# A change to a kernel

A Trainium2 kernel in Tile for eight cores. Each change is traced through the code before it is run; then its result is given, and at the end why.

## The inputs

From the reference program:

~~~python
kernel_name = 'mk_seq_preln_d1_jaxref_r8_61f6dc'
_drawn_inputs = setup_float32
def setup_float32(seed: int=0):
    np.random.seed(seed)
    _w = jnp.asarray
    def _L0_attn_setup():
        import jax, jax.numpy as jnp
        import numpy as np
        N_HEADS = 16
        HEAD_DIM = 64
        ROPE_THETA = 10000.0
        EPS = 1e-06
        def _rmsnorm(x, w):
            rms = jnp.sqrt(jnp.mean(jnp.square(x), axis=-1, keepdims=True) + EPS)
            return x / rms * w
        def _rope(x, cos, sin):
            x1, x2 = jnp.split(x, 2, axis=-1)
            return jnp.concatenate([x1 * cos - x2 * sin, x1 * sin + x2 * cos], axis=-1)
        key = jax.random.key(0)
        ks = jax.random.split(key, 3)
        B, T, C = (2, 256, 128)
        x = jax.random.normal(ks[0], (B, T, C), dtype=jnp.float32)
        wqkv = jax.random.normal(ks[1], (3 * N_HEADS * HEAD_DIM, C), dtype=jnp.float32) * C ** (-0.5)
        wo = jax.random.normal(ks[2], (C, N_HEADS * HEAD_DIM), dtype=jnp.float32) * (N_HEADS * HEAD_DIM) ** (-0.5)
        q_norm_w = jnp.ones((HEAD_DIM,), dtype=jnp.float32)
        k_norm_w = jnp.ones((HEAD_DIM,), dtype=jnp.float32)
        return {'x': x, 'wqkv': wqkv, 'wo': wo, 'q_norm_w': q_norm_w, 'k_norm_w': k_norm_w}
    _L0_attn_in = _L0_attn_setup()
    def _L0_ffn_setup():
        import math
        import jax, jax.numpy as jnp
        import numpy as np
        NUM_EXPERTS = 16
        TOP_K = 2
        CAPACITY_FACTOR = 1.25
        key = jax.random.key(0)
        k1, k2, k3, k4 = jax.random.split(key, 4)
        d, dff, E = (128, 512, NUM_EXPERTS)
        x = jax.random.normal(k1, (4, 256, d), dtype=jnp.float32)
        router_w = jax.random.normal(k2, (E, d), dtype=jnp.float32) * d ** (-0.5)
        router_b = jnp.zeros((E,), dtype=jnp.float32)
        w1 = jax.random.normal(k3, (E, d, dff), dtype=jnp.float32) * 0.02
        b1 = jnp.zeros((E, dff), dtype=jnp.float32)
        w2 = jax.random.normal(k4, (E, dff, d), dtype=jnp.float32) * 0.02
        b2 = jnp.zeros((E, d), dtype=jnp.float32)
        return {'x': x, 'router_w': router_w, 'router_b': router_b, 'w1': w1, 'b1': b1, 'w2': w2, 'b2': b2}
    _L0_ffn_in = _L0_ffn_setup()
    _d = {'L0_attn_x': _L0_attn_in['x'], 'L0_attn_wqkv': _L0_attn_in['wqkv'], 'L0_attn_wo': _L0_attn_in['wo'], 'L0_attn_q_norm_w': _L0_attn_in['q_norm_w'], 'L0_attn_k_norm_w': _L0_attn_in['k_norm_w'], 'L0_ffn_router_w': _L0_ffn_in['router_w'], 'L0_ffn_router_b': _L0_ffn_in['router_b'], 'L0_ffn_w1': _L0_ffn_in['w1'], 'L0_ffn_b1': _L0_ffn_in['b1'], 'L0_ffn_w2': _L0_ffn_in['w2'], 'L0_ffn_b2': _L0_ffn_in['b2']}
    _x0 = _d['L0_attn_x']
    _d['L0_attn_x'] = jax.random.normal(jax.random.fold_in(jax.random.key(0), 1), (8, 512, 128), dtype=_x0.dtype)
    del _x0
    return _d
def setup_float32(seed=0):
    import zlib
    import numpy as np
    out = dict(_drawn_inputs(seed))
    spreads = {'L0_attn_q_norm_w': (1.0, 0.2),
     'L0_attn_k_norm_w': (1.0, 0.2),
     'L0_ffn_router_b': (0.0, 0.294),
     'L0_ffn_b1': (0.0, 0.455),
     'L0_ffn_b2': (0.0, 0.1)}
    factors = {}
    for name, (base, spread) in spreads.items():
        noise = np.random.default_rng([zlib.crc32(name.encode()), seed]).standard_normal(out[name].shape)
        drawn = base * np.exp(spread * noise) if base else spread * noise
        out[name] = jnp.asarray(drawn.astype(out[name].dtype))
    for name, factor in factors.items():
        out[name] = (out[name] * factor).astype(out[name].dtype)
    return out
def setup_inputs():
    return {k: jnp.asarray(v).astype(jnp.bfloat16) for k, v in setup_float32(0).items()}
~~~

## The kernel

This version passes the check below. Parts that the changes do not touch are left out, as marked.

~~~python
import numpy as np
import ml_dtypes
import concourse.bass as bass
import concourse.tile as tile
from concourse import mybir
BF = mybir.dt.bfloat16
F32 = mybir.dt.float32
I32 = mybir.dt.int32
ALU = mybir.AluOpType
ACTF = mybir.ActivationFunctionType
AX = mybir.AxisListType
T, C, H, D, E, F = 512, 128, 16, 64, 16, 512
NT = T // 128
CAP = 640
LIMIT = 60.0
def input_shard_spec():
    return {"L0_attn_x": (("core_a", "core_b", "hbm"), None, None)}
def _consts():
    p = np.arange(128)
    ident = np.eye(128)
    blk = (p[:, None] // 32 == p[None, :] // 32) / 64.0
    tri = (p[None, :] >= p[:, None]).astype(np.float64)
    su = (p[:, None] < p[None, :]).astype(np.float64)
# ... lines 24 to 33 stand in the diff
    qw, kw = ins["L0_attn_q_norm_w"], ins["L0_attn_k_norm_w"]
    rw, rb = ins["L0_ffn_router_w"], ins["L0_ffn_router_b"]
    w1, b1, w2, b2 = ins["L0_ffn_w1"], ins["L0_ffn_b1"], ins["L0_ffn_w2"], ins["L0_ffn_b2"]
# ... lines 37 to 43 stand in the diff
        cp = st.enter_context(tc.sbuf_pool(name="const", bufs=1))
        wks = ExitStack()
        wk = wks.enter_context(tc.sbuf_pool(name="work", bufs=2))
        st.enter_context(tc.manual_schedule(engines={ET.PE, ET.Activation, ET.DVE, ET.Pool}))
        ps = ExitStack()
        ps_s = ps.enter_context(tc.psum_pool(name="ps_s", bufs=2))
        ps_o = ps.enter_context(tc.psum_pool(name="ps_o", bufs=1))
        ps_m = ps.enter_context(tc.psum_pool(name="ps_m", bufs=2))
        V, S, P, X = nc.vector, nc.scalar, nc.gpsimd, nc.tensor
        zt = cp.tile([128, 512], BF, name="zt")
        V.memset(zt[:], 0.0)
        def warm(n):
            pw = ps_m.tile([128, 512], F32, name="m")
            for _ in range(n):
                X.matmul(pw[:], zt[:, 0:128], zt[:], start=True, stop=True)
        warm(8)
        xs = cp.tile([128, NT, C], BF, name="xs")
        nc.sync.dma_start(out=xs[:], in_=x.rearrange("b (p j) c -> p (b j) c", j=NT))
        wrow = cp.tile([4, 32], BF, name="wrow")
        S.dma_start(out=wrow[0:2, :], in_=qw.rearrange("(h i) -> h i", h=2))
        S.dma_start(out=wrow[2:4, :], in_=kw.rearrange("(h i) -> h i", h=2))
        S.preload_act_table_set("natural_log_exp_and_others")
        cb = cp.tile([128, 648], BF, name="cb")
        nc.sync.dma_start(out=cb[:], in_=cb_d[:, 0:648])
        wqk = cp.tile([128, 4, 2, 2, C], BF, name="wqk")
        def load_qk(g):
            for n in range(2):
                for h in range(2):
                    src = wqkv[1024 * n + 256 * g:1024 * n + 256 * g + 256, :].rearrange("(j h i) c -> h j i c", j=4, h=2)[h]
                    nc.sync.dma_start(out=wqk[:, g, n, h, :], in_=src)
        load_qk(0)
        cs = cp.tile([128, 1024], BF, name="cs")
        nc.sync.dma_start(out=cs[:], in_=cb_d[:, 648:648 + 1024])
        wvs = cp.tile([128, 8, C], BF, name="wvs")
        nc.sync.dma_start(out=wvs[:], in_=wqkv[2048:3072, :].rearrange("(n p) c -> p n c", p=128))
        for g in range(1, 4):
            load_qk(g)
        wosb = cp.tile([128, 8, 128], BF, name="wosb")
# ... lines 82 to 93 stand in the diff
        w2sb = cp.tile([128, E, 4, C], BF, name="w2sb")
        for q in range(4):
            nc.sync.dma_start(out=w1sb[:, 4 * q:4 * q + 4], in_=w1.rearrange("e d f -> d e f")[:, 4 * q:4 * q + 4])
            nc.sync.dma_start(out=w2sb[:, 4 * q:4 * q + 4], in_=w2.rearrange("e (k p) d -> p e k d", p=128)[:, 4 * q:4 * q + 4])
        ident, blk, tri, su, ones = (cb[:, 128 * i:128 * i + 128] for i in range(5))
        cos, sin = cs[:, 0:512], cs[:, 512:1024]
        pid = nc.gpsimd.partition_id()
        rmask = cp.tile([128, 8], F32, name="rmask")
        nc.gpsimd.dma_start(out=rmask[:], in_=rm_d[bass.ds(pid, 1), :].broadcast_to([128, 8]))
        va = cp.tile([128, NT, H, 65], BF, name="va")
        P.memset(va[:, :, :, 64:65], 1.0)
        st6 = wk.tile([128, NT, 6], F32, name="l1st")
        mv = wk.tile([128, NT, 2], F32, name="l1mv")
        rs = wk.tile([128, NT], F32, name="l1rs")
        for t in range(NT):
            V.bn_stats(out=st6[:, t, :], in_=xs[:, t, :])
        for t in range(NT):
            V.bn_aggr(out=mv[:, t, :], in_=st6[:, t, :])
        S.activation(out=rs[:], in_=mv[:, :, 1], func=ACTF.Ln, bias=1e-5)
        S.activation(out=rs[:], in_=rs[:], func=ACTF.Exp, scale=-0.5)
        wexp = cp.tile([4, 4, 32], BF, name="wexp")
        V.tensor_copy(wexp[:], wrow[:].unsqueeze(1).broadcast_to([4, 4, 32]))
        wf = cp.tile([128, 4], F32, name="wf")
        pr = ps_m.tile([128, 4], F32, name="m")
        X.matmul(pr[:], wexp[:].rearrange("k j i -> k (j i)"), ident[0:4, 0:4], start=True, stop=True)
        xn = cp.tile([128, NT, C], BF, name="xn")
        for t in range(NT):
            (V if t < 3 else P).tensor_scalar(out=xn[:, t, :], in0=xs[:, t, :], scalar1=mv[:, t, 0:1], scalar2=rs[:, t:t + 1], op0=ALU.subtract, op1=ALU.mult)
        S.copy(wf[:], pr[:])
        tab = cp.tile([128, 4, 2, 512], BF, name="tab")
        def table(eng, i):
            tr, hf = ((cos, 0), (sin, 1), (sin, 0), (cos, 1))[i]
            for n in range(2):
                eng.tensor_scalar(out=tab[:, i, n, :], in0=tr, scalar1=wf[:, 2 * n + hf:2 * n + hf + 1], scalar2=0.125 if n == 0 else 1.0, op0=ALU.mult, op1=ALU.mult)
        wqT = cp.tile([128, 4, 2, 2, 128], BF, name="wqT")
        def trans_qk(g, evac):
            pw = ps_m.tile([128, 512], BF, name="m")
            for n in range(4):
                X.transpose(pw[:, 128 * n:128 * n + 128], wqk[:, g, n // 2, n % 2, :], ident)
            evac(wqT[:, g].rearrange("c n h m -> c (n h m)"), pw[:])
        xT = cp.tile([128, T], BF, name="xT")
        pt = ps_m.tile([128, 512], BF, name="m")
        for t in range(NT):
            X.transpose(pt[:, 128 * t:128 * t + 128], xn[:, t, :], ident)
        V.tensor_copy(xT[:].rearrange("c (p j) -> c j p", j=NT), pt[:].rearrange("c (j p) -> c j p", j=NT))
        trans_qk(0, S.copy)
        table(P, 1)
        table(V, 0)
        table(V, 2)
        table(V, 3)
        wvT = cp.tile([128, 1024], BF, name="wvT")
        def trans_v(b, evac):
            pw = ps_m.tile([128, 512], BF, name="m")
            for n in range(4):
                X.transpose(pw[:, 128 * n:128 * n + 128], wvs[:, 4 * b + n, :], ident)
            evac(wvT[:, 512 * b:512 * b + 512], pw[:])
        def v_proj(t, b, evac):
            pv = ps_m.tile([128, 512], F32, name="m")
# ... lines 152 to 158 stand in the diff
            for n in range(4):
                X.transpose(pw[:, 128 * n:128 * n + 128], wosb[:, 4 * b + n, :], ident)
            evac(woT[:, 4 * b:4 * b + 4].rearrange("c n e -> c (n e)"), pw[:])
        def trans_small():
            pr = ps_m.tile([128, 16], BF, name="m")
            X.transpose(pr[:], rwsb[:], ident[0:16, 0:16])
            V.tensor_copy(rwT[:], pr[:])
            pr = ps_m.tile([128, 64], BF, name="m")
            X.transpose(pr[:], b1sb[:], ident[0:64, 0:64])
            V.tensor_copy(b1T[:], pr[:])
        oT = cp.tile([128, 8, T], BF, name="oT")
        RAa = cp.tile([128, 4, 2, 512], BF, name="RAa")
        RBa = cp.tile([128, 4, 2, 512], BF, name="RBa")
        offs = [0, 512, 896, 1152]
        G = [dict() for _ in range(4)]
        def proj(g, hf, evq, evk):
            d = G[g]
            qkx = d["qk%d" % hf] = wk.tile([128, 2, 512], BF, name="qk%d" % hf)
            for n, ev in enumerate((evq, evk)):
                pq = ps_m.tile([128, 512], F32, name="m")
                X.matmul(pq[:], wqT[:, g, n, hf, :], xT[:], start=True, stop=True)
                ev(qkx[:, n, :], pq[:])
        def square(g, hf):
            d = G[g]
            sq = d["sq%d" % hf] = wk.tile([128, 2, 512], BF, name="sq%d" % hf)
            V.tensor_mul(sq[:], d["qk%d" % hf][:], d["qk%d" % hf][:])
        def rope(g):
            d = G[g]
            A, B = d["qk0"], d["qk1"]
            d["t"] = ta, tb, td, te = [wk.tile([128, 2, 512], BF, name=nm) for nm in ("ta", "tb", "td", "te")]
            P.tensor_mul(tb[:], B[:], tab[:, 1])
            V.tensor_mul(ta[:], A[:], tab[:, 0])
            V.tensor_mul(td[:], A[:], tab[:, 2])
            V.tensor_mul(te[:], B[:], tab[:, 3])
        def ssq(g, n):
            d = G[g]
            d["p%d" % n] = pss = ps_m.tile([128, 512], F32, name="m")
            for hf in range(2):
                X.matmul(pss[:], blk, d["sq%d" % hf][:, n, :], start=hf == 0, stop=hf == 1)
        def ln(g, n):
            d = G[g]
            if n == 0:
                d["ln"] = wk.tile([128, 2, 512], F32, name="ln")
            S.activation(out=d["ln"][:, n, :], in_=d["p%d" % n][:], func=ACTF.Ln, bias=1e-6)
        def rstd(g):
            d = G[g]
            d["rr"] = wk.tile([128, 2, 512], BF, name="rr")
            S.activation(out=d["rr"][:], in_=d["ln"][:], func=ACTF.Exp, scale=-0.5)
        def fin_a(g):
            d = G[g]
            ta, tb, td, te = d["t"]
            V.tensor_add(td[:], td[:], te[:])
        def fin_b(g, eng):
            ta, tb, td, te = G[g]["t"]
            eng.tensor_sub(ta[:], ta[:], tb[:])
        def fin_c(g):
            d = G[g]
# ... lines 216 to 218 left out
        def scores(g, j):
            d = G[g]
# ... lines 221 to 223 left out
            w = T - 128 * j
            sp = [ps_s.tile([128, 2, 512], F32, name="s") for _ in range(2)]
            for hf, R in enumerate((RBa, RAa)):
                for h in range(4):
                    b = 32 * h
                    X.matmul(sp[h // 2][:, h % 2, 0:w], R[b:b + 32, g, 1, 128 * j:128 * j + 128], R[b:b + 32, g, 0, 128 * j:T], start=hf == 0, stop=hf == 1, tile_position=(b, 0))
            for hp in range(2):
                S.activation(out=pT[:, 2 * hp:2 * hp + 2, offs[j]:offs[j] + w], in_=sp[hp][:, :, 0:w], func=ACTF.Exp)
        def sel(g, j):
            v = G[g]["pT"][:, :, offs[j]:offs[j] + 128]
            P.affine_select(out=v, in_=v, pattern=[[0, 4], [1, 128]], compare_op=ALU.is_ge, fill=0.0, base=0, channel_multiplier=-1)
        def pv(g, i):
            d = G[g]
            if i == 0:
                d["ob"] = wk.tile([128, 4, 4, 64], BF, name="ob")
            if i % 2 == 0:
                d["po"] = ps_o.tile([128, 2, 512], F32, name="o")
# ... lines 241 to 251 left out
        def pvt(g, ip, last=False):
            d = G[g]
            pt = ps_m.tile([128, 2, 256], BF, name="m")
# ... lines 255 to 258 left out
        vc, sc = V.tensor_copy, S.copy
# ... lines 260 to 277 left out
        S.activation(out=d["sq1"][:], in_=d["qk1"][:], func=ACTF.Square)
# ... lines 279 to 295 left out
        def wo_part(lo, hi, px, stop=False):
# ... lines 297 to 300 left out
        V.tensor_reduce(out=am[:], in_=wrow[:], op=ALU.max, axis=AX.X, apply_absolute_value=True)
# ... lines 302 to 306 left out
        V.reduce_max(out=bq[:], in_=amx[:].rearrange("o (n h) -> o n h", n=2), axis=AX.X)
        bd2 = cp.tile([1, 1], F32, name="bd2")
        V.tensor_mul(bd2[:], bq[:, 0:1], bq[:, 1:2])
        flag = cp.tile([1, 1], I32, name="flag")
        V.tensor_scalar(out=flag[:], in0=bd2[:], scalar1=LIMIT / 8.0, scalar2=None, op0=ALU.is_gt)
        px = None
        for g in range(4):
            n, m, p = g + 1, g + 2, g - 1
            scores(g, 0)
            if n < 4:
# ... lines 317 to 321 left out
                fin_b(n, P)
# ... lines 323 to 329 left out
            else:
                v_pair(0, 0, sc)
            if g == 3:
                trans_small()
                unsafe = nc.values_load(flag[:], engines=(ET.PE, ET.Activation, ET.DVE, ET.Pool, ET.SP), min_val=0, max_val=1)
# ... lines 335 to 345 left out
            else:
                v_pair(2, 0, sc)
            if g == 1:
                trans_qk(3, vc)
            scores(g, 2)
            if m < 4:
                proj(m, 0, sc, vc)
# ... lines 353 to 357 left out
            if g == 1:
                trans_v(1, sc)
            if g == 2:
                v_proj(0, 1, sc)
                v_proj(1, 1, vc)
                trans_wo(0, sc)
            if g == 3:
# ... lines 365 to 368 left out
                px = ps_m.tile([128, NT, C], F32, name="m")
# ... lines 370 to 372 left out
            if m < 4:
                proj(m, 1, sc, vc)
                square(m, 1)
            if g == 2:
                v_proj(2, 1, sc)
                v_proj(3, 1, vc)
                trans_wo(1, sc)
            if p >= 0 and g < 3:
                norm(p, 1)
            if g == 3:
                wo_part(4, 6, px)
        pv(3, 2)
        pv(3, 3)
        norm(3, 1)
# ... lines 387 to 393 stand in the diff
        wo_part(6, 8, px, True)
        fks = ExitStack()
        fk = fks.enter_context(tc.sbuf_pool(name="fall", bufs=1))
        with tc.If(unsafe > 0, preferred_fallthrough_block=False):
            fM = fk.tile([128, 896], F32, name="fM")
            P.memset(fM[:], 0.0)
            P.affine_select(out=fM[:], in_=fM[:], pattern=[[-1, 896]], compare_op=ALU.is_ge, fill=-1e30, base=384, channel_multiplier=1)
            with tc.For_i(0, 4, 1) as gi:
                Rg = fk.tile([128, 2, 2, 512], BF, name="fR")
                V.tensor_copy(Rg[:, 0], RAa[:, bass.ds(gi, 1)].rearrange("p g n t -> p (g n) t"))
                V.tensor_copy(Rg[:, 1], RBa[:, bass.ds(gi, 1)].rearrange("p g n t -> p (g n) t"))
                vg = fk.tile([128, NT, 4, 65], BF, name="fv")
                for j in range(NT):
                    V.tensor_copy(vg[:, j], va[:, j, bass.ds(gi * 4, 4), :])
                fob = fk.tile([128, 4, 4, 64], BF, name="ob")
                with tc.For_i(0, 4, 1) as qi:
                    Rq = fk.tile([128, 2, 128], BF, name="fq")
                    V.tensor_copy(Rq[:], Rg[:, :, 0, bass.ds(qi * 128, 128)])
                    for h in range(4):
                        b = 32 * h
                        sp = ps_s.tile([128, 2, 512], F32, name="s")
                        for hf in range(2):
                            X.matmul(sp[:, 0, :], Rq[b:b + 32, hf, :], Rg[b:b + 32, hf, 1, :], start=hf == 0, stop=hf == 1, tile_position=(b, 0))
                        sb = fk.tile([128, 512], F32, name="fs")
                        V.tensor_add(sb[:], sp[:, 0, :], fM[:, bass.ds(384 - qi * 128, 512)])
                        nm = fk.tile([128, 1], F32, name="fm")
                        V.reduce_max(out=nm[:], in_=sb[:], axis=AX.X)
                        V.tensor_scalar(out=nm[:], in0=nm[:], scalar1=-1.0, scalar2=None, op0=ALU.mult)
                        pb_ = fk.tile([128, 512], BF, name="fp")
                        S.activation(out=pb_[:], in_=sb[:], func=ACTF.Exp, bias=nm[:])
                        ptp = ps_o.tile([128, 512], BF, name="o")
                        for j in range(NT):
                            X.transpose(ptp[:, 128 * j:128 * j + 128], pb_[:, 128 * j:128 * j + 128], ident)
                        pts = fk.tile([128, 512], BF, name="ft")
                        V.tensor_copy(pts[:], ptp[:])
                        po = ps_s.tile([128, 2, 512], F32, name="s")
                        for j in range(NT):
                            X.matmul(po[:, 0, 0:65], pts[:, 128 * j:128 * j + 128], vg[:, j, h, :], start=j == 0, stop=j == NT - 1)
                        rd = fk.tile([128, 1], F32, name="frd")
                        V.reciprocal(rd[:], po[:, 0, 64:65])
                        V.tensor_scalar(out=fob[:, bass.ds(qi, 1), h].rearrange("p q d -> p (q d)"), in0=po[:, 0, 0:64], scalar1=rd[:], scalar2=None, op0=ALU.mult)
                for ip in range(2):
                    pt = ps_o.tile([128, 2, 256], BF, name="o")
                    for i in range(2):
                        for n in range(2):
                            X.transpose(pt[:, n, 128 * i:128 * i + 128], fob[:, 2 * ip + i, 2 * n:2 * n + 2, :].rearrange("p h d -> p (h d)"), ident)
                    V.tensor_copy(oT[:, bass.ds(gi * 2, 2), 256 * ip:256 * ip + 256], pt[:])
            wo_part(0, 8, px, True)
        fks.close()
        V.tensor_add(x2[:], px[:], xs[:])
        for t in range(NT):
            V.bn_stats(out=st6[:, t, :], in_=x2[:, t, :])
        for t in range(NT):
            V.bn_aggr(out=mv[:, t, :], in_=st6[:, t, :])
# ... lines 448 to 570 stand in the diff
            inc = cc.remote_dma_broadcast_einops(every[:], ob_[:].rearrange("p t c -> p (t c)"), remote_sem=recv, repeat="R p f -> S p R f")
            cc.wait_inc(recv, inc, acquire=[every[:]])
        ov = out.rearrange("b (p j) c -> p b (j c)", j=NT)
        for r in range(2):
            nc.sync.dma_start(out=ov[:, 4 * r:4 * r + 4], in_=every[:, 4 * r:4 * r + 4])
~~~

## The check

Each version is built for the chip and then run in the instruction-level simulator with its race detector on. The run must end, and the outputs must be finite and agree with the reference within bounds. A version can fail by a data race, a semaphore race, a deadlock, NaN or inf, wrong values, a read of memory that it has not written, or a refusal by the build. The simulator fills memory that was never written with NaN and refuses most reads of bytes that still belong to an earlier tile. Tile gives a tile its slot at its first write; tiles of one tag take their slots in the order in which the code first writes them, while other ready work may be reordered; a deadlock over slots is found when the kernel is built.

## Change 1, to the kernel above

~~~diff
--- before.py
+++ after.py
@@ -24,10 +24,35 @@
     ones = np.ones((128, 128))
     ind = (p[:, None] // 32 == np.arange(4)[None, :]) / 64.0
     pad = np.zeros((128, 4))
+    io = np.broadcast_to(np.repeat(np.where(p < BS, 1.0 + p, -0.5), 4)[None, :], (128, 512))
+    bd = p[:, None] == np.arange(512)[None, :] // 128
     inv = 1.0 / 10000.0 ** (np.arange(0, 64, 2, dtype=np.float32) / 64)
     fr = np.arange(T, dtype=np.float32)[None, :] * inv[p % 32][:, None]
-    allc = np.concatenate([ident, blk, tri, su, ones, ind, pad, np.cos(fr), np.sin(fr)], 1)
+    allc = np.concatenate([ident, blk, tri, su, ones, ind, pad, np.cos(fr), np.sin(fr), io, bd], 1)
     return allc.astype(ml_dtypes.bfloat16)
+ND = 2
+BS = 64
+NI = 2
+NTH = 512 // BS - 1
+NOV = 1024 // (BS + 1)
+BM = ()
+ORDER = (
+    "xlP lgh up.0.3 xlc up.1.3 gu.0.3 up.0.2 lgl lg gu.1.3 up.0.0 max dn.0.0 gu.0.0 dn.0.1 mask lsh up.1.2 dn.1.0 "
+    "gu.0.2 tot pc pre fa dn.1.1 cnt th fav dn.1.2 gu.1.2 up.1.0 pos gA fb up.0.1 gu.1.0 up.1.1 slot fbv slP gu.1.1 "
+    "dn.1.3 dn.0.2 slc:V dn.0.3 do.1:A S.1 S.5 do.0:A G.1 S.11 G.5 xg.1:A S.7 gu.0.1 U.1 xg.5:V G.11 gB.0 ge.1 S.10 "
+    "U.5 xg.11:V G.10 gB.1 U.11 S.13 G.7 xg.10:A gB.2 D.1 S.3 ge.5 U.10 xg.7:V G.13 gB.3 yb.1:V G.3 gB.4 xg.13:V "
+    "ge.11 U.7 xg.3:V gB.5 D.5 S.8 gB.6 G.8 yb.5:V gB.8 ge.7 gB.7 U.13 S.12 acc.0 D.11 xg.8:V G.12 S.4 gTP ge.13 "
+    "xg.12:V D.7 yb.11:V G.4 gTc:V yb.7:V b2 xg.4:A S.6 D.13 ge.10 S.0 gs.1 acc.1 yb.13:V G.6 S.9 gsc.1 xg.6:V gs.2 "
+    "sp.4:V U.4 sp.5:V U.8 sp.6:V ge.4 U.12 sp.7:V D.10 gsc.2 G.9 S.2 G.0 sp.9:V ge.8 U.6 sp.10:V D.4 sp.11:V C.5 "
+    "sp.8:V C.11 xg.9:A xg.0:V U.3 yb.10:A yb.4:V ge.6 gs.0 fbw D.8 gsc.0 fc G.2 sp.2:V ge.12 C.10 sp.0:V D.6 fcv "
+    "C.4 C.7 sp.3:V xg.2:A fd ge.3 sp.1:V yb.6:V U.0 yb.8:V U.9 fdv D.12 ge.0 U.2 D.3 C.6 yb.12:V yb.3:V C.8 ge.9 "
+    "S.14 D.0 S.15 C.3 G.14 yb.0:V ge.2 gs.3 xg.14:V U.14 gsc.3 D.9 sp.13:V ge.14 G.15 sp.12:V D.2 xg.15:V tr.14 "
+    "yb.9:V U.15 yb.2:V sp.14:A tr.15 D.14 sp.15:V ge.15 C.12 C.9 yb.14:V C.13 C.14 C.0 D.15 C.2 yb.15:V C.1 C.15 "
+)
+def _fconsts():
+    p = np.arange(128)
+    thr = np.where(p[:, None] < ND, 1e9, BS * np.arange(1.0, NTH + 1)[None, :])
+    return np.concatenate([thr, np.broadcast_to(np.arange(NOV)[None, :], (128, NOV)), p[:, None], np.where(p < BS, 1.0 + p, -0.5)[:, None]], 1).astype(np.float32)
 def kernel(tc: tile.TileContext, ins: dict, outs: list) -> None:
     nc = tc.nc
     x, wqkv, wo = ins["L0_attn_x"], ins["L0_attn_wqkv"], ins["L0_attn_wo"]
@@ -37,7 +62,7 @@
     out = outs[0]
     cb_d = nc.inline_tensor(_consts(), name="kconst_bf")
     rm_d = nc.inline_tensor(np.tril(np.ones((8, 8), np.float32), -1), name="kconst_rank")
-    idf_d = nc.inline_tensor(np.eye(128, dtype=np.float32), name="kconst_idf")
+    fc_d = nc.inline_tensor(_fconsts(), name="kconst_f32")
     from contextlib import ExitStack
     ET = mybir.EngineType
     with ExitStack() as st:
@@ -82,12 +107,19 @@
         nc.sync.dma_start(out=wosb[:], in_=wo.rearrange("c (n e) -> c n e", e=128))
         b1sb = cp.tile([64, 128], BF, name="b1sb")
         nc.sync.dma_start(out=b1sb[:], in_=b1.rearrange("e (k f) -> (e k) f", f=128))
-        idf = cp.tile([128, 128], F32, name="idf")
-        nc.sync.dma_start(out=idf[:], in_=idf_d[:, :])
+        fc = cp.tile([128, NTH + NOV + 2], F32, name="fc")
+        nc.sync.dma_start(out=fc[:], in_=fc_d[:, :])
+        io = cp.tile([128, 512], BF, name="io")
+        nc.sync.dma_start(out=io[:], in_=cb_d[:, 1672:2184])
+        kbd = cp.tile([4, 512], BF, name="kbd")
+        nc.sync.dma_start(out=kbd[:], in_=cb_d[0:4, 2184:2696])
+        b1r = cp.tile([4, E, 128], BF, name="b1r")
+        nc.sync.dma_start(out=b1r[:], in_=b1.rearrange("e (k f) -> k e f", f=128))
+        thr, iov, icol, ipl = fc[:, 0:NTH], fc[:, NTH:NTH + NOV], fc[:, NTH + NOV:NTH + NOV + 1], fc[:, NTH + NOV + 1:NTH + NOV + 2]
         rwsb = cp.tile([16, C], BF, name="rwsb")
         nc.sync.dma_start(out=rwsb[:], in_=rw[:, :])
-        rbs = cp.tile([1, E], BF, name="rbs")
-        nc.sync.dma_start(out=rbs[:], in_=rb.rearrange("(o e) -> o e", o=1))
+        rbs = cp.tile([128, E], BF, name="rbs")
+        nc.sync.dma_start(out=rbs[:], in_=rb.rearrange("(o e) -> o e", o=1).broadcast_to([128, E]))
         b2sb = cp.tile([16, 128], BF, name="b2sb")
         nc.sync.dma_start(out=b2sb[:], in_=b2[:, :])
         w1sb = cp.tile([128, E, F], BF, name="w1sb")
@@ -152,7 +184,7 @@
             X.matmul(pv[:], xT[:, 128 * t:128 * t + 128], wvT[:, 512 * b:512 * b + 512], start=True, stop=True)
             evac(va[:, t, 8 * b:8 * b + 8, 0:64], pv[:].rearrange("p (h d) -> p h d", d=64))
         woT = cp.tile([128, 8, 128], BF, name="woT")
-        rwT = cp.tile([128, 16], F32, name="rwT")
+        rwT = cp.tile([128, 16], BF, name="rwT")
         b1T = cp.tile([128, 64], F32, name="b1T")
         def trans_wo(b, evac):
             pw = ps_m.tile([128, 512], BF, name="m")
@@ -387,7 +419,6 @@
         pvt(3, 0)
         pvt(3, 1)
         x2 = cp.tile([128, NT, C], F32, name="x2")
-        xn2 = cp.tile([128, NT, C], F32, name="xn2")
         st6 = wk.tile([128, NT, 6], F32, name="l2st")
         mv = wk.tile([128, NT, 2], F32, name="l2mv")
         rs = wk.tile([128, NT], F32, name="l2rs")
@@ -448,123 +479,310 @@
         S.activation(out=rs[:], in_=mv[:, :, 1], func=ACTF.Ln, bias=1e-5)
         S.activation(out=rs[:], in_=rs[:], func=ACTF.Exp, scale=-0.5)
         S.preload_act_table_set("gelu_and_others")
+        warm(7)
+        xc = cp.tile([128, NT, C], F32, name="xc")
+        xh = cp.tile([128, NT, C], BF, name="xh")
+        xl = cp.tile([128, NT, C], BF, name="xl")
+        V.tensor_sub(xc[:], x2[:], mv[:, :, 0:1].broadcast_to([128, NT, C]))
+        rsb = rs[:].unsqueeze(2).broadcast_to([128, NT, C])
+        for u in (0, 2):
+            V.tensor_mul(xh[:, u:u + 2], xc[:, u:u + 2], rsb[:, u:u + 2])
         for t in range(NT):
-            (P if t == 0 else V).tensor_scalar(out=xn2[:, t, :], in0=x2[:, t, :], scalar1=mv[:, t, 0:1], scalar2=rs[:, t:t + 1], op0=ALU.subtract, op1=ALU.mult)
-        x2Tf = cp.tile([128, T], F32, name="x2Tf")
+            V.scalar_tensor_tensor(out=xl[:, t], in0=xc[:, t], scalar=rs[:, t:t + 1], in1=xh[:, t], op0=ALU.mult, op1=ALU.subtract)
         x2T = cp.tile([128, T], BF, name="x2T")
-        pt = ps_m.tile([128, 512], F32, name="m")
-        for t in (1, 2, 3, 0):
-            X.transpose(pt[:, 128 * t:128 * t + 128], xn2[:, t, :], idf[:])
+        pt = ps_m.tile([128, 512], BF, name="m")
+        for t in range(NT):
+            X.transpose(pt[:, 128 * t:128 * t + 128], xh[:, t, :], ident)
         S.copy(x2T[:], pt[:])
-        V.tensor_copy(x2Tf[:], pt[:])
         ps.close()
         wks.close()
         mp = st.enter_context(tc.sbuf_pool(name="moe", bufs=1))
         hp = st.enter_context(tc.sbuf_pool(name="hp", bufs=2))
-        ps_h = st.enter_context(tc.psum_pool(name="ps_h", bufs=4))
-        ps_y = st.enter_context(tc.psum_pool(name="ps_y", bufs=3))
-        ps_r = st.enter_context(tc.psum_pool(name="ps_r", bufs=1))
-        HT = {}
-        def up(e, k):
-            if k == 0:
-                HT[e] = hp.tile([128, 4, T], BF, name="hT")
-            ph = ps_h.tile([128, 512], F32, name="h")
+        ps_h = st.enter_context(tc.psum_pool(name="ps_h", bufs=3))
+        ps_y = st.enter_context(tc.psum_pool(name="ps_y", bufs=2))
+        ps_r = st.enter_context(tc.psum_pool(name="ps_r", bufs=2))
+        ps_c = st.enter_context(tc.psum_pool(name="ps_c", bufs=1))
+        vc, sc = V.tensor_copy, S.copy
+        NM = E - ND
+        NBLK = NM + NI
+        GG = [(a, min(a + 4, NBLK)) for a in range(0, NBLK, 4)]
+        CH = ((0, 3), (3, 6), (6, 10), (10, NM))
+        mt = lambda shape, dt, nm: mp.tile(shape, dt, name=nm)
+        acc, gt = mt([128, NT, C], F32, "acc"), mt([128, NT, E], F32, "gt")
+        HT, HB = mt([128, ND, 4, T], BF, "HT"), mt([128, NBLK, 4, 128], BF, "HB")
+        YD = mt([128, ND, NT, C], F32, "YD")
+        SP = mt([128, NBLK, 128, NT], BF, "SP")
+        GT = mt([128, NBLK, T], BF, "GT")
+        xg, YB = mt([128, NBLK, 128], BF, "xg"), mt([128, NBLK, C], BF, "YB")
+        gs = mt([128, NBLK], F32, "gs")
+        slot = mt([128, E, NT], BF, "slot")
+        slo, gco, bco = mt([128, NI, NT], BF, "slo"), mt([128, NI, NT], BF, "gco"), mt([128, NI, 4], F32, "bco")
+        gtb, gk = mt([128, NT, E], BF, "gtb"), mt([128, NT, E], F32, "gk")
+        xlT, slT, gT = mt([128, T], BF, "xlT"), mt([16, T], BF, "slT"), mt([16, T], BF, "gT")
+        lg, lsh, th = (mt([128, NT, E], F32, n_) for n_ in ("lg", "lsh", "th"))
+        m8, ms = mt([128, NT, 8], F32, "m8"), mt([128, NT], F32, "ms")
+        mask, pre, tot = mt([128, NT, E], BF, "mask"), mt([128, NT, E], BF, "pre"), mt([128, E], BF, "tot")
+        pos, gpos, pm = (mt([128, NT, E], F32, n_) for n_ in ("pos", "gpos", "pm"))
+        den, ks, kr = (mt([128, NT], F32, n_) for n_ in ("den", "ks", "kr"))
+        cnt, off = mt([128, E], F32, "cnt"), mt([128, E], F32, "off")
+        call, cm = mt([128, 8, E], F32, "call"), mt([128, 8, E], F32, "cm")
+        BC = GT
+        sld = tc.dram_tile([E, T], BF, name="sld")
+        eid, base = mt([1, NOV + 1], I32, "eid"), mt([128, NOV], F32, "base")
+        n3, nov = mt([16, NTH], F32, "n3"), mt([16, 1], BF, "nov")
+        os_, ge_ = mt([16, 2], F32, "os_"), mt([16, NOV], F32, "ge_")
+        selT, ef, fb = mt([16, NOV], BF, "selT"), mt([16, 2], BF, "ef"), mt([16, 128], BF, "fb")
+        pcm = ps_c.tile([128, NT, C], F32, name="c")
+        P.memset(pre[:, 0, :], 0.0)
+        krb = kr[:].unsqueeze(2).broadcast_to([128, NT, E])
+        iot = io[:].rearrange("p (s t) -> p s t", t=NT)
+        Z, EV = {}, {}
+        PT, ET_ = NT - 1, lambda w: w.rearrange("p e f -> p (e f)")
+        rt = lambda shape, dt=F32: ps_r.tile(shape, dt, name="r")
+        def copy(eng, out_, in_):
+            (S.copy if eng == "A" else V.tensor_copy)(out_, in_)
+        def f_up(e, k):
+            Z["up", e, k] = ph = ps_h.tile([128, 512], F32, name="h")
             X.matmul(ph[:], w1sb[:, e, 128 * k:128 * k + 128], x2T[:], start=True, stop=True)
-            S.activation(out=HT[e][:, k, :], in_=ph[:], func=ACTF.Gelu, bias=b1T[:, 4 * e + k:4 * e + k + 1])
-        PY = {}
-        def down(e, t):
+        def f_gu(e, k):
+            S.activation(out=HT[:, e, k, :], in_=Z["up", e, k][:], func=ACTF.Gelu, bias=b1T[:, 4 * e + k:4 * e + k + 1])
+        def f_dn(e, t):
             if t == 0:
-                PY[e] = ps_y.tile([128, NT, C], F32, name="y")
+                Z["y", e] = ps_y.tile([128, NT, C], F32, name="y")
             for k in range(4):
-                X.matmul(PY[e][:, t, :], HT[e][:, k, 128 * t:128 * t + 128], w2sb[:, e, k, :], start=k == 0, stop=k == 3)
-        def accum(e):
-            for t in range(NT):
-                V.scalar_tensor_tensor(out=acc[:, t, :], in0=PY[e][:, t, :], scalar=gt[:, t, e:e + 1], in1=acc[:, t, :], op0=ALU.mult, op1=ALU.add)
-        for k in range(4):
-            up(0, k)
-        pl = ps_r.tile([128, NT, E], F32, name="r")
-        for t in range(NT):
-            X.matmul(pl[:, t, :], ones[0:1, :], rbs[:], start=True, stop=False)
-            X.matmul(pl[:, t, :], x2Tf[:, 128 * t:128 * t + 128], rwT[:], start=False, stop=True)
-        lg = mp.tile([128, NT, E], F32, name="lg")
-        V.tensor_copy(lg[:], pl[:])
-        m8 = mp.tile([128, NT, 8], F32, name="m8")
-        for t in range(NT):
-            V.max(out=m8[:, t, :], in_=lg[:, t, :])
-        mask = mp.tile([128, NT, E], BF, name="mask")
-        V.tensor_tensor(out=mask[:], in0=lg[:], in1=m8[:, :, 1:2].broadcast_to([128, NT, E]), op=ALU.is_ge)
-        lsh = mp.tile([128, NT, E], F32, name="lsh")
-        ms = mp.tile([128, NT], F32, name="ms")
-        V.tensor_add(ms[:], m8[:, :, 0], m8[:, :, 1])
-        V.scalar_tensor_tensor(out=lsh[:], in0=ms[:].unsqueeze(2).broadcast_to([128, NT, E]), scalar=-0.5, in1=lg[:], op0=ALU.mult, op1=ALU.add)
-        pos = mp.tile([128, NT, E], F32, name="pos")
-        pm = mp.tile([128, NT, E], F32, name="pm")
-        den = mp.tile([128, NT], F32, name="den")
-        gt = mp.tile([128, NT, E], F32, name="gt")
-        acc = mp.tile([128, NT, C], F32, name="acc")
-        pe_ = mp.tile([128, NT, E], F32, name="pe_")
-        cnt = mp.tile([128, E], F32, name="cnt")
-        call = mp.tile([128, 8, E], F32, name="call")
-        def router_a():
-            S.activation(out=pe_[:], in_=lsh[:], func=ACTF.Tanh)
-            pc = ps_r.tile([128, E], F32, name="r")
-            for t in range(NT):
-                X.matmul(pc[:], ones, mask[:, t, :], start=t == 0, stop=t == NT - 1)
-            V.tensor_copy(cnt[:], pc[:])
+                X.matmul(Z["y", e][:, t, :], HT[:, e, k, 128 * t:128 * t + 128], w2sb[:, e, k, :], start=k == 0, stop=k == 3)
+        def f_do(eng, e):
+            copy(eng, YD[:, e], Z["y", e][:])
+        def f_acc(e):
+            P.tensor_mul(YD[:, e], YD[:, e], gt[:, :, e:e + 1].broadcast_to([128, NT, C]))
+            P.tensor_add(acc[:], YD[:, e], (acc if Z.get("acc") else x2)[:])
+            Z["acc"] = True
+        def f_lgh():
+            Z["pl"] = rt([128, NT, E])
+            for t in range(NT):
+                X.matmul(Z["pl"][:, t, :], x2T[:, 128 * t:128 * t + 128], rwT[:], start=t == 0, stop=False)
+        def f_xlP():
+            Z["xl"] = rt([128, T], BF)
+            for t in range(NT):
+                X.transpose(Z["xl"][:, 128 * t:128 * t + 128], xl[:, t, :], ident)
+        def f_xlc():
+            V.tensor_copy(xlT[:], Z["xl"][:])
+        def f_lgl():
+            for t in range(NT):
+                X.matmul(Z["pl"][:, t, :], xlT[:, 128 * t:128 * t + 128], rwT[:], start=False, stop=t == NT - 1)
+        def f_lg():
+            V.tensor_add(lg[:], Z["pl"][:], rbs[:].unsqueeze(1).broadcast_to([128, NT, E]))
+        def f_max():
+            for t in range(NT):
+                V.max(out=m8[:, t, :], in_=lg[:, t, :])
+        def f_mask():
+            V.tensor_tensor(out=mask[:], in0=lg[:], in1=m8[:, :, 1:2].broadcast_to([128, NT, E]), op=ALU.is_ge)
+            P.tensor_copy(pre[:, 1, :], mask[:, 0, :])
+        def f_tot():
+            with nc.allow_low_precision("counts up to 4"):
+                V.reduce_sum(out=tot[:], in_=mask[:].rearrange("p t e -> p e t"), axis=AX.X)
+        def f_pc():
+            Z["pc"] = rt([128, 2, E])
+            X.matmul(Z["pc"][:, 0, :], su, tot[:], start=True, stop=True)
+            X.matmul(Z["pc"][:, 1, :], ones, tot[:], start=True, stop=True)
+        def f_cnt():
+            V.tensor_copy(cnt[:], Z["pc"][:, 1, :])
             with tc.collective(replica_groups=[list(range(8))], shared_outs=[call[:]], sems=1) as cc:
                 (recv,) = cc.sems
                 inc = cc.remote_dma_broadcast_einops(call[:], cnt[:], remote_sem=recv, repeat="R p f -> S p R f")
                 cc.wait_inc(recv, inc, acquire=[call[:]])
-            pp = ps_r.tile([128, NT, E], F32, name="r")
-            for t in range(NT):
-                for u in range(NT):
-                    X.matmul(pp[:, t, :], su, mask[:, u, :], start=u == 0, stop=t == 0 and u == NT - 1)
-                for u in range(t):
-                    X.matmul(pp[:, t, :], ident, mask[:, u, :], start=False, stop=u == t - 1)
-            V.tensor_copy(pos[:], pp[:])
-            V.scalar_tensor_tensor(out=pm[:], in0=pe_[:], scalar=1.0, in1=mask[:], op0=ALU.add, op1=ALU.mult)
+        def f_pre():
+            V.tensor_add(pre[:, 2, :], mask[:, 0, :], mask[:, 1, :])
+            V.tensor_sub(pre[:, 3, :], tot[:], mask[:, 3, :])
+        def f_pos():
+            V.tensor_tensor(out=pos[:], in0=pre[:], in1=Z["pc"][:, 0:1, :].broadcast_to([128, NT, E]), op=ALU.add)
+        def f_slot():
+            V.scalar_tensor_tensor(out=slot[:].rearrange("p e t -> p t e"), in0=pos[:], scalar=1.0, in1=mask[:], op0=ALU.add, op1=ALU.mult)
+        def f_slP():
+            Z["sl"] = rt([16, T], BF)
+            for t in range(NT):
+                X.transpose(Z["sl"][:, 128 * t:128 * t + 128], slot[:, :, t], ident)
+        def f_slc(eng):
+            copy(eng, slT[:], Z["sl"][:])
+            nc.sync.dma_start(out=sld[:, :], in_=slT[:])
+            for lo, hi in CH:
+                nc.sync.dma_start(out=BC[:, lo:hi], in_=sld[ND + lo:ND + hi, :].unsqueeze(0).broadcast_to([128, hi - lo, T]))
+        def f_lsh():
+            V.tensor_add(ms[:], m8[:, :, 0], m8[:, :, 1])
+            V.scalar_tensor_tensor(out=lsh[:], in0=ms[:].unsqueeze(2).broadcast_to([128, NT, E]), scalar=-0.5, in1=lg[:], op0=ALU.mult, op1=ALU.add)
+        def f_th():
+            S.activation(out=th[:], in_=lsh[:], func=ACTF.Tanh)
+        def f_gA():
+            V.scalar_tensor_tensor(out=pm[:], in0=th[:], scalar=1.0, in1=mask[:], op0=ALU.add, op1=ALU.mult)
             V.reduce_sum(out=den[:], in_=pm[:], axis=AX.X)
-        def router_b():
-            cm = mp.tile([128, 8, E], F32, name="cm")
-            V.tensor_mul(cm[:], call[:], rmask[:].unsqueeze(2).broadcast_to([128, 8, E]))
-            off = mp.tile([128, E], F32, name="off")
-            V.reduce_sum(out=off[:], in_=cm[:].rearrange("p r e -> p e r"), axis=AX.X)
-            V.tensor_add(pos[:], pos[:], off[:].unsqueeze(1).broadcast_to([128, NT, E]))
-            V.scalar_tensor_tensor(out=gt[:], in0=pos[:], scalar=float(CAP), in1=pm[:], op0=ALU.is_lt, op1=ALU.mult)
-            ks = mp.tile([128, NT], F32, name="ks")
-            V.reduce_sum(out=ks[:], in_=gt[:], axis=AX.X)
-            V.scalar_tensor_tensor(out=ks[:], in0=den[:], scalar=1e-9, in1=ks[:], op0=ALU.mult, op1=ALU.add)
-            V.reciprocal(ks[:], ks[:])
-            V.tensor_mul(gt[:], gt[:], ks[:].unsqueeze(2).broadcast_to([128, NT, E]))
-        def router_c():
-            gT = mp.tile([16, T], BF, name="gT")
-            pg = ps_r.tile([16, T], F32, name="r")
-            for t in range(NT):
-                X.transpose(pg[:, 128 * t:128 * t + 128], gt[:, t, :], idf[:])
-            V.tensor_copy(gT[:], pg[:])
-            pb = ps_r.tile([128, NT, C], F32, name="r")
-            for t in range(NT):
-                X.matmul(pb[:, t, :], gT[:, 128 * t:128 * t + 128], b2sb[:], start=True, stop=True)
-            V.tensor_add(acc[:], pb[:], x2[:])
-        for k in range(4):
-            up(1, k)
-        for e in range(E):
-            for t in range(NT):
-                if e and e + 1 < E:
-                    up(e + 1, t)
-                down(e, t)
-            if e == 0:
-                router_a()
-            if e == 2:
-                router_b()
-                router_c()
-                accum(0)
-                accum(1)
-                accum(2)
-            if e > 2:
-                accum(e)
+        GB = [
+            lambda: V.tensor_mul(cm[:], call[:], rmask[:].unsqueeze(2).broadcast_to([128, 8, E])),
+            lambda: V.reduce_sum(out=off[:], in_=cm[:].rearrange("p r e -> p e r"), axis=AX.X),
+            lambda: V.tensor_add(gpos[:], pos[:], off[:].unsqueeze(1).broadcast_to([128, NT, E])),
+            lambda: V.scalar_tensor_tensor(out=gk[:], in0=gpos[:], scalar=float(CAP), in1=pm[:], op0=ALU.is_lt, op1=ALU.mult),
+            lambda: V.reduce_sum(out=ks[:], in_=gk[:], axis=AX.X),
+            lambda: V.scalar_tensor_tensor(out=ks[:], in0=den[:], scalar=1e-9, in1=ks[:], op0=ALU.mult, op1=ALU.add),
+            lambda: V.reciprocal(kr[:], ks[:]),
+            lambda: V.tensor_mul(gtb[:], gk[:], krb),
+            lambda: P.tensor_mul(gt[:], gk[:], krb),
+        ]
+        def f_gB(j):
+            GB[j]()
+        def f_gTP():
+            Z["gT"] = rt([16, T], BF)
+            for t in range(NT):
+                X.transpose(Z["gT"][:, 128 * t:128 * t + 128], gtb[:, t, :], ident)
+        def f_gTc(eng):
+            copy(eng, gT[:], Z["gT"][:])
+        def f_b2():
+            for t in range(NT):
+                X.matmul(pcm[:, t, :], gT[:, 128 * t:128 * t + 128], b2sb[:], start=t == 0, stop=False)
+        def f_fa():
+            Z["fa"] = rt([16, 1])
+            X.matmul(Z["fa"][:], tot[:], ones[:, 0:1], start=True, stop=True)
+        def f_fav():
+            V.tensor_tensor(out=n3[:], in0=Z["fa"][:].broadcast_to([16, NTH]), in1=thr[0:16], op=ALU.is_gt)
+            with nc.allow_low_precision("small counts"):
+                V.reduce_sum(out=nov[:], in_=n3[:], axis=AX.X)
+        def f_fb():
+            Z["fb"] = po = rt([16, 2])
+            X.matmul(po[:, 0:1], su[0:16, 0:16], nov[:], start=True, stop=True)
+            X.matmul(po[:, 1:2], su[0:16, 0:16], nov[:], start=True, stop=False)
+            X.matmul(po[:, 1:2], ident[0:16, 0:16], nov[:], start=False, stop=True)
+        def f_fbv():
+            V.tensor_copy(os_[:], Z["fb"][:])
+            V.tensor_copy(ef[:, 0:1], icol[0:16])
+            V.tensor_scalar(out=ge_[:], in0=iov[0:16], scalar1=os_[:, 0:1], scalar2=None, op0=ALU.is_ge)
+            V.tensor_scalar(out=ef[:, 1:2], in0=os_[:, 0:1], scalar1=-1.0, scalar2=-63.0, op0=ALU.mult, op1=ALU.add)
+        def f_fbw():
+            V.scalar_tensor_tensor(out=selT[:], in0=iov[0:16], scalar=os_[:, 1:2], in1=ge_[:], op0=ALU.is_lt, op1=ALU.mult)
+            V.tensor_copy(fb[:], ef[:, 1:2].broadcast_to([16, 128]))
+        def f_fc():
+            Z["fc"] = po = rt([128, 2, NOV + 1])
+            X.matmul(po[0:1, 0, 0:NOV], ef[:, 0:1], selT[:], start=True, stop=True)
+            X.matmul(po[0:1, 0, NOV:NOV + 1], ones[0:16, 0:1], nov[:], start=True, stop=True)
+            X.matmul(po[:, 1, 0:NOV], fb[:], selT[:], start=True, stop=True)
+        def f_fcv():
+            V.tensor_copy(eid[:], Z["fc"][0:1, 0, :])
+            V.tensor_tensor(out=base[:], in0=Z["fc"][:, 1, 0:NOV], in1=iov, op=ALU.add)
+            V.tensor_scalar(out=base[:], in0=base[:], scalar1=64.0, scalar2=float(BS), op0=ALU.add, op1=ALU.mult)
+        def pick(sl, gc, bc, bs, ev):
+            mk = hp.tile([128, NT], F32, name="mk")
+            V.scalar_tensor_tensor(out=mk[:], in0=pos[:, :, bass.ds(ev, 1)].rearrange("p t e -> p (t e)"), scalar=1.0, in1=mask[:, :, bass.ds(ev, 1)].rearrange("p t e -> p (t e)"), op0=ALU.add, op1=ALU.mult)
+            V.tensor_scalar(out=sl, in0=mk[:], scalar1=bs, scalar2=None, op0=ALU.subtract)
+            V.tensor_copy(gc, gt[:, :, bass.ds(ev, 1)].rearrange("p t e -> p (t e)"))
+            V.tensor_copy(bc, b1T[:, bass.ds(ev * 4, 4)])
+        def f_fd():
+            for b in range(NI):
+                EV[b] = nc.values_load(eid[:, b:b + 1], engines=(ET.PE, ET.DVE), min_val=0, max_val=E - 1)
+        def f_fdv():
+            for b in range(NI):
+                pick(slo[:, b], gco[:, b], bco[:, b], base[:, b:b + 1], EV[b])
+        def f_S(i):
+            s_ = slot[:, ND + i, :] if i < NM else slo[:, i - NM, :]
+            V.tensor_tensor(out=SP[:, i], in0=iot, in1=s_.unsqueeze(1).broadcast_to([128, 128, NT]), op=ALU.is_equal)
+        def f_G(i):
+            Z["G", i] = pg = rt([128, 128])
+            for t in range(NT):
+                X.matmul(pg[:], xh[:, t, :], SP[:, i, :, t], start=t == 0, stop=t == PT)
+        def f_xg(eng, i):
+            copy(eng, xg[:, i], Z["G", i][:])
+        def f_U(i):
+            e = ND + i
+            Z["U", i] = ph = ps_h.tile([128, 4, 128], F32, name="h")
+            if i in BM:
+                w = b1r[:, e, :] if i < NM else ET_(b1r[:, bass.ds(EV[i - NM], 1), :])
+                X.matmul(ph[:].rearrange("p k s -> p (k s)"), w, kbd[:], start=True, stop=False)
+            for k in range(4):
+                w = w1sb[:, e, 128 * k:128 * k + 128] if i < NM else ET_(w1sb[:, bass.ds(EV[i - NM], 1), 128 * k:128 * k + 128])
+                X.matmul(ph[:, k, :], w, xg[:, i, :], start=i not in BM, stop=i not in BM or k == 3)
+        def f_ge(i):
+            if i in BM:
+                S.activation(out=HB[:, i], in_=Z["U", i][:], func=ACTF.Gelu)
+                return
+            for k in range(4):
+                b_ = b1T[:, 4 * (ND + i) + k:4 * (ND + i) + k + 1] if i < NM else bco[:, i - NM, k:k + 1]
+                S.activation(out=HB[:, i, k, :], in_=Z["U", i][:, k, :], func=ACTF.Gelu, bias=b_)
+        def f_D(i):
+            Z["D", i] = py = ps_y.tile([128, C], F32, name="y")
+            for k in range(4):
+                w = w2sb[:, ND + i, k, :] if i < NM else ET_(w2sb[:, bass.ds(EV[i - NM], 1), k, :])
+                X.matmul(py[:], HB[:, i, k, :], w, start=k == 0, stop=k == 3)
+        def f_yb(eng, i):
+            copy(eng, YB[:, i], Z["D", i][:])
+        def f_gs(j):
+            lo, hi = GG[j]
+            Z["gs", j] = pg = rt([128, 4])
+            for i in range(lo, hi):
+                for t in range(NT):
+                    g_ = gtb[:, t, ND + i:ND + i + 1] if i < NM else gco[:, i - NM, t:t + 1]
+                    X.matmul(pg[:, i - lo:i - lo + 1], SP[:, i, :, t], g_, start=t == 0, stop=t == PT)
+        def f_gsc(j):
+            lo, hi = GG[j]
+            V.tensor_copy(gs[:, lo:hi], Z["gs", j][:, 0:hi - lo])
+        def f_tr(i):
+            Z["tr", i] = pt = rt([128, T], BF)
+            for t in range(NT):
+                X.transpose(pt[:, 128 * t:128 * t + 128], SP[:, i, :, t], ident)
+        def f_sp(eng, i):
+            if i < NM:
+                V.tensor_scalar(out=GT[:, i], in0=BC[:, i], scalar1=ipl, scalar2=gs[:, i:i + 1], op0=ALU.is_equal, op1=ALU.mult)
+            elif eng == "A":
+                S.activation(out=GT[:, i], in_=Z["tr", i][:], func=ACTF.Copy, scale=gs[:, i:i + 1])
+            else:
+                V.tensor_scalar(out=GT[:, i], in0=Z["tr", i][:], scalar1=gs[:, i:i + 1], scalar2=None, op0=ALU.mult)
+        def f_C(i):
+            Z["C"] = Z.get("C", 0) + 1
+            for t in range(NT):
+                X.matmul(pcm[:, t, :], GT[:, i, 128 * t:128 * t + 128], YB[:, i], start=False, stop=Z["C"] == NBLK and t == PT)
+        fns = {k_[2:]: v_ for k_, v_ in locals().items() if k_.startswith("f_")}
+        for tok in ORDER.split():
+            nm_, _, eng = tok.partition(":")
+            nm_, *args = nm_.split(".")
+            fns[nm_](*([eng] if nm_ in ("do", "slc", "gTc", "xg", "yb", "sp") else []), *map(int, args))
+        nov_r = nc.values_load(eid[:, NOV:NOV + 1], engines=(ET.PE, ET.Activation, ET.DVE, ET.Pool, ET.SP), min_val=0, max_val=NOV)
         ob_ = mp.tile([128, NT, C], BF, name="ob_")
-        V.tensor_copy(ob_[:], acc[:])
+        with tc.If(nov_r > NI, preferred_fallthrough_block=False):
+            with tc.For_i(NI, nov_r, 1) as b:
+                ev = nc.values_load(eid[:, bass.ds(b, 1)], engines=(ET.PE, ET.DVE), min_val=0, max_val=E - 1)
+                sl = mp.tile([128, NT], BF, name="sl")
+                gc = mp.tile([128, NT], BF, name="gc")
+                bc = mp.tile([128, 4], F32, name="bc")
+                bs = mp.tile([128, 1], F32, name="bs")
+                V.tensor_copy(bs[:], base[:, bass.ds(b, 1)])
+                pick(sl[:], gc[:], bc[:], bs[:], ev)
+                So = mp.tile([128, 128, NT], BF, name="So")
+                V.tensor_tensor(out=So[:], in0=iot, in1=sl[:].unsqueeze(1).broadcast_to([128, 128, NT]), op=ALU.is_equal)
+                pg = ps_r.tile([128, 132], F32, name="r")
+                for t in range(NT):
+                    X.matmul(pg[:, 0:128], xh[:, t, :], So[:, :, t], start=t == 0, stop=t == NT - 1)
+                for t in range(NT):
+                    X.matmul(pg[:, 128:129], So[:, :, t], gc[:, t:t + 1], start=t == 0, stop=t == NT - 1)
+                xo = mp.tile([128, 129], F32, name="xo")
+                V.tensor_copy(xo[:], pg[:, 0:129])
+                xob = mp.tile([128, 128], BF, name="xob")
+                V.tensor_copy(xob[:], xo[:, 0:128])
+                pt = ps_r.tile([128, T], BF, name="r")
+                for t in range(NT):
+                    X.transpose(pt[:, 128 * t:128 * t + 128], So[:, :, t], ident)
+                GTo = mp.tile([128, T], BF, name="GTo")
+                S.copy(GTo[:], pt[:])
+                ph = ps_h.tile([128, 4, 128], F32, name="h")
+                for k in range(4):
+                    X.matmul(ph[:, k, :], w1sb[:, bass.ds(ev, 1), 128 * k:128 * k + 128].rearrange("p e f -> p (e f)"), xob[:], start=True, stop=True)
+                Ho = mp.tile([128, 4, 128], BF, name="Ho")
+                for k in range(4):
+                    S.activation(out=Ho[:, k, :], in_=ph[:, k, :], func=ACTF.Gelu, bias=bc[:, k:k + 1])
+                py = ps_y.tile([128, C], F32, name="y")
+                for k in range(4):
+                    X.matmul(py[:], Ho[:, k, :], w2sb[:, bass.ds(ev, 1), k, :].rearrange("p e c -> p (e c)"), start=k == 0, stop=k == 3)
+                Yo = mp.tile([128, C], BF, name="Yo")
+                V.tensor_scalar(out=Yo[:], in0=py[:], scalar1=xo[:, 128:129], scalar2=None, op0=ALU.mult)
+                pa = ps_h.tile([128, NT, C], F32, name="h")
+                for t in range(NT):
+                    X.matmul(pa[:, t, :], GTo[:, 128 * t:128 * t + 128], Yo[:], start=True, stop=True)
+                V.tensor_add(acc[:], acc[:], pa[:])
+        V.tensor_add(ob_[:], acc[:], pcm[:])
         every = mp.tile([128, 8, NT * C], BF, name="every")
         with tc.collective(replica_groups=[list(range(8))], shared_outs=[every[:]], sems=1) as cc:
             (recv,) = cc.sems
~~~

### Trace

1. The hunks in order.
   - `_consts` gains `io` (512 columns) and `bd` (512 columns), so the inline table grows to 2696 columns. New globals are `ND=2`, `BS=64`, `NI=2`, `NTH=7`, `NOV=15`, `BM=()` and the issue list `ORDER`.
   - `idf_d` becomes `fc_d`.
   - New tiles `fc`, `io`, `kbd`, `b1r`; `rbs` becomes [128, 16] by a broadcast DMA.
   - `rwT` becomes BF. `xn2` goes; `xc`, `xh`, `xl` come; the transposes become bf16.
   - PSUM pools become `h` 3, `y` 2, `r` 2, `c` 1.
   - The expert loop is replaced by `f_*` functions called in the order of `ORDER`: two dense experts, 14 gathered ones, two overflow blocks, then a dynamic loop for further overflow.
   - The output add takes `acc` and `pcm`.

2. Constants. 648 + 512 + 512 = 1672, which is where `io` is read (`1672:2184`); `bd` follows at `2184:2696`. `fc` has 7 + 15 + 2 = 24 columns on both sides. `BS` is global and set before `_consts()` is called. These slices agree.

3. LayerNorm split. `xh` is written in two halves (u = 0, 2) and `xl` reads `xh[:, t]` afterwards. `pt` is a BF PSUM tile and `xh` is BF with a BF `ident`. `x2T` is written by `S.copy(x2T[:], pt[:])` before the pools close. All names are written before they are read.

4. PSUM space. 3 + 2 + 2 + 1 = 8 banks. Each tile is at most [128, 4, 128] F32 = 2 KiB, one bank. This fits the eight banks.

5. SBUF. The large `moe` tiles are `HT` 8192, `HB`, `SP`, `GT` 16384 each, `YD`, `xg`, `YB` 4096 each, `every` 8192 and `acc` 2048. The smaller ones and the loop tiles bring the pool near 90 KiB. The printed constants come to about 109 KiB. The sum near 199 KiB is below the usable 208 KiB, with some lines left out.

6. Issue list, front. PE, Activation, DVE and Pool are under `manual_schedule`, so each engine takes its instructions in the order the list emits them. First tokens: `xlP lgh up.0.3 xlc up.1.3 gu.0.3 up.0.2 lgl lg gu.1.3 up.0.0 max dn.0.0 gu.0.0 dn.0.1`.
   - `xlc` reads `Z["xl"]` after `xlP`; `lgl` reads `xlT` after `xlc`; `lg` follows `lgl`. These are in order.
   - `lgh` has `start=t == 0`. The Trainium skill's PSUM page states that the first-matmul flag clears the whole bank's bits, so t = 1..3 overwrite and `lgl` adds. The sums are right.

7. Does `dn.0.0` have its input? `f_dn(0, 0)` runs `for k in range(4)` with the stationary operand `HT[:, 0, k, 0:128]`. The only writer of `HT` is `f_gu(e, k)`, `S.activation(out=HT[:, e, k, :], ...)`. Calls of `gu` emitted before `dn.0.0`: `gu.0.3` and `gu.1.3`. So `HT[:, 0, 3]` is written; `HT[:, 0, 0]`, `HT[:, 0, 1]` and `HT[:, 0, 2]` are not. `gu.0.0` is the very next token, `gu.0.2` comes after `dn.1.0`, and `gu.0.1` stands only after `S.7`.

8. Could another reading of the arguments save it? `map(int, args)` gives e = 0, t = 0 for `dn.0.0`, and the `k` loop is inside the function, so every `dn` needs all four `gu` of its expert. `HT` is one tile allocated in `mt`, with no memset or copy into it. Dependencies follow the order in which instructions are emitted: a write emitted later becomes a write-after-read, so `gu.0.0` would wait for `dn.0.0`, not the reverse. Nothing orders the missing writes first.

9. Middle and last trips. `dn.0.1` has `gu.0.3` and `gu.0.0` only. `dn.1.0` has `gu.1.3` only. `dn.0.3` and even `do.0:A`, which evacuates the expert's sum, precede `gu.0.1`. Only `dn.1.3`, after `gu.1.1`, has all its inputs. So seven of eight down projections read parts never written. `HT` lies in the new `moe` pool, partly where the closed `work` pool may have been; either way those bytes hold no data of this tile.

10. Remaining dependencies of the list.
   - `gs.1` follows S.4 to S.7; `gs.2` follows S.8 to S.11; `gs.0` follows S.2; `gs.3` follows S.14 and S.15.
   - Each `sp` of a group follows its `gsc`. `tr.14` and `tr.15` precede `sp.14`, `sp.15`.
   - Every `C.i` follows `yb.i` and `sp.i`; there are 16 of them, so `Z["C"] == NBLK` is met by `C.15`. `b2` starts the `pcm` bank before `C.5`.
   - `fbw` follows `fbv`, `fc` follows `fbw`, `fd` follows `fcv`, and `fdv` precedes `S.14`.

11. Slots of tag `h`. The fourth tile (`up.0.0`) needs `gu.0.3`, emitted before it; the eleventh (`U.11`) needs `gu.0.1`, emitted just before `U.1`. The late `gu` tokens do not deadlock here. `gu.0.0` only waits for a matmul that is free to run.

12. The in-place `GT`/`BC` alias: `f_sp` reads `BC[:, i]` and writes `GT[:, i]` with the same pattern, after the broadcast DMA in `f_slc`. Tile tracks that DMA's write, so this read has data.

13. Weighing. The read at `dn.0.0` of `HT[:, 0, 0]` is certain on every schedule, since PE meets it in list order and the writers come later with a dependence on it. It arrives early, before any gather, slot or overflow work. The read itself is refused or returns NaN fill, and NaN in `YD` would only be the consequence. The forecast is a failure by reading memory of `HT` that was never written.

Verdict before the run: it reads memory that it has not written, or goes out of bounds (chance of passing: 4 in 100).

### Result

The version read memory that it had not written, or went out of bounds.

~~~text
concourse.bass_interp.WorkerFailure: Worker process crashed during simulation: 1 (exit code 1), 2 (exit code 1), 3 (exit code 1), 4 (exit code 1), 5 (exit code 1), 6 (exit code 1), 7 (exit code 1), 8 (exit code 1)
Worker 1 raised RuntimeError: Attempt to read data for sbuf tensor HT_1245 (id: 138) accessed memory that's potentially conflicting with
- qk0_401 (line 208, id: 68)
- qk0_553 (line 208, id: 81)
~~~

## Trying a fix

Step 7 found this fault. Worker 1 refuses a read of HT_1245 (id 138) over bytes of qk0_401 and qk0_553, work-pool tiles from line 208: `dn.0.0` precedes three writers. Moving every early `dn` behind its expert's four `gu` also mends the seven listed in step 9.

~~~diff
--- before.py
+++ after.py
@@ -38,7 +38,7 @@
 BM = ()
 ORDER = (
-    "xlP lgh up.0.3 xlc up.1.3 gu.0.3 up.0.2 lgl lg gu.1.3 up.0.0 max dn.0.0 gu.0.0 dn.0.1 mask lsh up.1.2 dn.1.0 "
-    "gu.0.2 tot pc pre fa dn.1.1 cnt th fav dn.1.2 gu.1.2 up.1.0 pos gA fb up.0.1 gu.1.0 up.1.1 slot fbv slP gu.1.1 "
-    "dn.1.3 dn.0.2 slc:V dn.0.3 do.1:A S.1 S.5 do.0:A G.1 S.11 G.5 xg.1:A S.7 gu.0.1 U.1 xg.5:V G.11 gB.0 ge.1 S.10 "
+    "xlP lgh up.0.3 xlc up.1.3 gu.0.3 up.0.2 lgl lg gu.1.3 up.0.0 max gu.0.0 mask lsh up.1.2 "
+    "gu.0.2 tot pc pre fa cnt th fav gu.1.2 up.1.0 pos gA fb up.0.1 gu.1.0 up.1.1 slot fbv slP gu.1.1 "
+    "dn.1.0 dn.1.1 dn.1.2 dn.1.3 gu.0.1 dn.0.0 dn.0.1 dn.0.2 slc:V dn.0.3 do.1:A S.1 S.5 do.0:A G.1 S.11 G.5 xg.1:A S.7 U.1 xg.5:V G.11 gB.0 ge.1 S.10 "
     "U.5 xg.11:V G.10 gB.1 U.11 S.13 G.7 xg.10:A gB.2 D.1 S.3 ge.5 U.10 xg.7:V G.13 gB.3 yb.1:V G.3 gB.4 xg.13:V "
     "ge.11 U.7 xg.3:V gB.5 D.5 S.8 gB.6 G.8 yb.5:V gB.8 ge.7 gB.7 U.13 S.12 acc.0 D.11 xg.8:V G.12 S.4 gTP ge.13 "
~~~

All four `gu` of an expert now precede its first `dn`, so `HT` is written before each read. The three `h` slots and two `y` slots still have their releasing reads earlier in the list: both `do` tokens precede `D.1`. No space is added. The later tokens were recounted and each follows its producers. What remains is a value or synchronization fault in the gathered or overflow path that the early stop hid. Chance of passing: 82 in 100.

The patched version passed the check.

The pass confirms that the reordered tokens leave no refused read and that the recounted slot order builds. It does not prove the order for a chip, where the patched version was not run. The patch cures the fault: each `dn` now follows all four `gu` of its expert. For expert 0 it also moves `gu.0.1` forward, from behind `S.7` to in front of `dn.0.0`. It gives up the early placing of `dn.0.0`, `dn.0.1` and `dn.1.0` to `dn.1.2` between `up` and router tokens. No other place needs mending.

## Why change 1 failed

The rule comes from code and message: in straight-line code like this list, the bytes of a tile that a matmul reads must be written by an instruction emitted before the read; a write emitted later can only wait for that read. Before the change, the kernel called `up(0, k)` for all k, Gelu included, before `down(0, t)`.

A chip's result would be wrong too: by the code, the matmul would multiply stale data into expert 0's sum (not run).

The trace in hindsight. Step 7 decided it, by listing the `gu` tokens ahead of `dn.0.0`. Step 9's seven of eight recounts correctly, `dn.0.0` included. The 16 `C` tokens of step 10 and step 11's finding that the late `gu` tokens do not deadlock also hold. The result settles step 9's open point about where `HT` lies: partly on old `work` tiles. It also settles step 13's choice between refusal and NaN fill: the read was refused. Step 5's space total rested partly on left-out lines; the run reached simulation, so the build found room. The patched version passed with the later tokens unchanged, so the check found no second fault behind the first.

To carry over. When a hand-written issue list replaces a loop nest, check for each consumer token that every producer token of the bytes it reads stands earlier in the list. A token that loops inside over all chunks of a tile needs the producers of all those chunks.
